# A change to a kernel

A Trainium2 kernel in Tile. Each change is traced through the code before it is run; then its result is given, and at the end why.

## The inputs

From the reference program:

~~~python
kernel_name = 'mk_prb_d1_jaxref_r8_84e0dd'
~~~

The reference program's inputs, by name, type and shape:

~~~text
L0_attn_x: float32 [4, 512, 256]
L0_attn_Wq: float32 [256, 256]
L0_attn_Wk: float32 [64, 256]
L0_attn_Wv: float32 [64, 256]
L0_attn_Wp: float32 [256, 256]
L0_ffn_gate_w: float32 [16, 256]
L0_ffn_w_gate_up: float32 [16, 256, 352]
L0_ffn_w_down: float32 [16, 176, 256]
L0_ffn_shared_gate_up: float32 [256, 704]
L0_ffn_shared_down: float32 [352, 256]
~~~

## The kernel

This version passes the check below.

~~~python
from contextlib import ExitStack
import numpy as np
import concourse.bass as bass
import concourse.tile as tile
from concourse import mybir
from concourse._compat import with_exitstack
from concourse.masks import make_identity, make_upper_triangular
F32 = mybir.dt.float32
I32 = mybir.dt.int32
U32 = mybir.dt.uint32
AF = mybir.ActivationFunctionType
ALU = mybir.AluOpType
AX = mybir.AxisListType
P = 128
B, T, H = 4, 512, 256
NT = T // P
NTT = B * NT
NH = H // P
G, C, D = 4, 4, 16
SLOT = 32
HEADS = G * C + G
NQK = HEADS * D
NV = G * D
E, TOPK, I = 16, 2, 176
IH = I // 2
SI = 2 * I
SK = -(-SI // P)
NPROJ = NQK + NV + E
NB = (B * T * TOPK - E) // P + E
EPS = 1e-5
MASKED = -1e30
@with_exitstack
def tile_attn_moe_block(
    ctx: ExitStack, tc: tile.TileContext, x, w_in, w_p, w_gu, w_d, w_sg, w_su, w_sd, cos, sin, out
):
    nc = tc.nc
    const = ctx.enter_context(tc.tile_pool(name="const", bufs=1))
    sb = ctx.enter_context(tc.tile_pool(name="sb", bufs=2))
    dram = ctx.enter_context(tc.tile_pool(name="dram", bufs=1, space=bass.MemoryType.DRAM))
    psum = ctx.enter_context(tc.tile_pool(name="psum", bufs=7, space=bass.MemoryType.PSUM))
    psum_a = ctx.enter_context(tc.tile_pool(name="psum_a", bufs=1, space=bass.MemoryType.PSUM))
    def bank(name):
        return psum.tile([P, T], F32, tag="bank", name=name)
    xn = []
    for b in range(B):
        t = const.tile([P, NT, H], F32, name=f"xn_{b}")
        nc.sync.dma_start(out=t, in_=x[b].rearrange("(t p) h -> p t h", p=P))
        xn.append(t)
        if b == 0:
            w_in_sb = const.tile([P, NH, NPROJ], F32, name="w_in_sb")
            nc.scalar.dma_start(out=w_in_sb, in_=w_in.rearrange("(c p) n -> p c n", p=P))
    cos_sb = const.tile([P, NT, D], F32, name="cos_sb")
    nc.scalar.dma_start(out=cos_sb, in_=cos.rearrange("(t p) d -> p t d", p=P))
    sin_sb = const.tile([P, NT, D], F32, name="sin_sb")
    nc.scalar.dma_start(out=sin_sb, in_=sin.rearrange("(t p) d -> p t d", p=P))
    zeros = const.tile([P, H], F32, name="zeros")
    nc.vector.memset(zeros, 0.0)
    x_d = dram.tile([NB * P, H], F32, name="x_d")
    y_d = dram.tile([NB * P, H], F32, name="y_d")
    nc.sync.dma_start(
        out=x_d.rearrange("(p k) h -> p k h", p=P),
        in_=zeros.unsqueeze(1).to_broadcast([P, NB, H]),
    )
    w_sg_sb = const.tile([P, NH, SI], F32, name="w_sg_sb")
    nc.sync.dma_start(out=w_sg_sb, in_=w_sg.rearrange("(c p) n -> p c n", p=P))
    w_su_sb = const.tile([P, NH, SI], F32, name="w_su_sb")
    nc.sync.dma_start(out=w_su_sb, in_=w_su.rearrange("(c p) n -> p c n", p=P))
    w_sd_sb = const.tile([P, SK, H], F32, name="w_sd_sb")
    for k in range(SK):
        m = min(P, SI - k * P)
        nc.sync.dma_start(out=w_sd_sb[:m, k, :], in_=w_sd[k * P : k * P + m, :])
    w_p_sb = const.tile([P, NH, H], F32, name="w_p_sb")
    nc.sync.dma_start(out=w_p_sb, in_=w_p.rearrange("c p n -> p c n"))
    w_gu_sb = const.tile([P, NH, E * SI], F32, name="w_gu_sb")
    for c in range(NH):
        nc.sync.dma_start(out=w_gu_sb[:, c, :], in_=w_gu[c * P : (c + 1) * P, :])
    ident = const.tile([P, P], F32, name="ident")
    make_identity(nc, ident)
    before = const.tile([P, P], F32, name="before")
    make_upper_triangular(nc, before, val=1.0, diag=False)
    ones = const.tile([P, P], F32, name="ones")
    nc.gpsimd.memset(ones, 1.0)
    mask = const.tile([P, T], F32, name="mask")
    nc.gpsimd.memset(mask, 0.0)
    nc.gpsimd.affine_select(
        out=mask[:, T - P :],
        in_=mask[:, T - P :],
        compare_op=ALU.is_ge,
        fill=MASKED,
        base=0,
        pattern=[[-1, P]],
        channel_multiplier=1,
    )
    minus_half = const.tile([P, NT], F32, name="minus_half")
    nc.gpsimd.memset(minus_half, -0.5)
    def counted(name, shape, pattern):
        whole = const.tile([P, *shape], I32, name=f"{name}_i")
        nc.gpsimd.iota(whole, pattern=pattern, base=0, channel_multiplier=0)
        t = const.tile([P, *shape], F32, name=name)
        nc.gpsimd.tensor_copy(t, whole)
        return t
    places = counted("places", [E], [[1, E]])
    filled = counted("filled", [E], [[P, E]])
    blocks = counted("blocks", [NB], [[1, NB]])
    earlier = const.tile([P, E, E], F32, name="earlier")
    nc.gpsimd.memset(earlier, 1.0)
    nc.gpsimd.affine_select(
        out=earlier,
        in_=earlier,
        compare_op=ALU.is_gt,
        fill=0.0,
        base=0,
        pattern=[[1, E], [-1, E]],
        channel_multiplier=0,
    )
    qk_pad, v_pad = [], []
    for n in range(3):
        t = const.tile([P, HEADS, SLOT], F32, name=f"qk_pad_{n}")
        nc.gpsimd.memset(t, 0.0)
        nc.gpsimd.memset(t[:, C * G :, D : D + 1], 1.0)
        qk_pad.append(t)
    for n in range(2):
        t = const.tile([P, NT, G, SLOT], F32, name=f"v_pad_{n}")
        nc.gpsimd.memset(t, 0.0)
        nc.gpsimd.memset(t[:, :, :, D : D + 1], 0.5)
        v_pad.append(t)
    xnT = const.tile([P, NH, B * T], F32, name="xnT")
    picks = const.tile([P, TOPK, NTT, E], F32, name="picks")
    share = const.tile([P, TOPK, NTT], F32, name="share")
    rank = psum_a.tile([P, T], F32, tag="av", name="rank")
    def route(b):
        xt = xn[b]
        mv = sb.tile([P, NT, 2], F32, tag="mv", name=f"mv_{b}")
        for t in range(NT):
            st = sb.tile([P, 6], F32, tag="st", name=f"st_{b}_{t}")
            nc.vector.bn_stats(st, xt[:, t, :])
            nc.vector.bn_aggr(mv[:, t, :], st)
        rstd = sb.tile([P, NT], F32, tag="rstd", name=f"rstd_{b}")
        nc.vector.tensor_scalar(rstd, mv[:, :, 1], EPS, None, ALU.add)
        nc.gpsimd.tensor_tensor(rstd, rstd, minus_half, ALU.pow)
        for t in range(NT):
            nc.vector.tensor_scalar(
                xt[:, t, :], xt[:, t, :], mv[:, t, 0:1], rstd[:, t : t + 1], ALU.subtract, ALU.mult
            )
        for c in range(NH):
            tp = bank(f"xnT_ps_{b}_{c}")
            for t in range(NT):
                nc.tensor.transpose(tp[:, t * P : (t + 1) * P], xt[:, t, c * P : (c + 1) * P], ident)
            nc.scalar.copy(xnT[:, c, b * T : (b + 1) * T], tp)
        lg = bank(f"lg_{b}")[:, : NT * E].rearrange("p (t e) -> p t e", e=E)
        for t in range(NT):
            for c in range(NH):
                nc.tensor.matmul(
                    lg[:, t, :],
                    xnT[:, c, b * T + t * P : b * T + (t + 1) * P],
                    w_in_sb[:, c, NQK + NV :],
                    start=(c == 0),
                    stop=(c == NH - 1),
                )
        top = sb.tile([P, NT], F32, tag="top", name=f"top_{b}")
        nc.vector.tensor_reduce(top, lg, AX.X, ALU.max)
        sc = sb.tile([P, NT, E], F32, tag="sc", name=f"sc_{b}")
        nc.vector.tensor_tensor(sc, lg, top.unsqueeze(2).to_broadcast([P, NT, E]), ALU.subtract)
        nc.scalar.activation(sc, sc, AF.Exp)
        den = sb.tile([P, NT], F32, tag="den", name=f"den_{b}")
        nc.vector.tensor_reduce(den, sc, AX.X, ALU.add)
        nc.vector.reciprocal(den, den)
        nc.vector.tensor_tensor(sc, sc, den.unsqueeze(2).to_broadcast([P, NT, E]), ALU.mult)
        best = sb.tile([P, NT, 8], F32, tag="best", name=f"best_{b}")
        place = sb.tile([P, NT, 8], U32, tag="place", name=f"place_{b}")
        for t in range(NT):
            nc.vector.max(best[:, t, :], sc[:, t, :])
            nc.vector.max_index(place[:, t, :], best[:, t, :], sc[:, t, :])
        placed = sb.tile([P, NT, TOPK], F32, tag="placed", name=f"placed_{b}")
        nc.vector.tensor_copy(placed, place[:, :, :TOPK])
        tiles = slice(b * NT, (b + 1) * NT)
        for k in range(TOPK):
            nc.vector.tensor_tensor(
                picks[:, k, tiles, :],
                placed[:, :, k : k + 1].to_broadcast([P, NT, E]),
                places.unsqueeze(1).to_broadcast([P, NT, E]),
                ALU.is_equal,
            )
            nc.vector.tensor_scalar(share[:, k, tiles], best[:, :, k], 0.5, None, ALU.mult)
        both = sb.tile([P, NT, E], F32, tag="both", name=f"both_{b}")
        nc.vector.tensor_tensor(both, picks[:, 0, tiles, :], picks[:, 1, tiles, :], ALU.add)
        nc.tensor.matmul(
            rank[:, b * NT * E : (b + 1) * NT * E],
            before,
            both.rearrange("p t e -> p (t e)"),
            start=(b == 0),
            stop=False,
            skip_group_check=True,
        )
        for t in range(NT):
            n = NTT - (b * NT + t)
            nc.tensor.matmul(
                rank[:, (NTT + 1 - n) * E : (NTT + 1) * E].rearrange("p (n e) -> p n e", e=E),
                ones,
                both[:, t : t + 1, :].to_broadcast([P, n, E]),
                start=False,
                stop=(b == B - 1 and t == NT - 1),
                skip_group_check=True,
            )
    slot = const.tile([P, TOPK, NTT], I32, name="slot")
    owner = const.tile([P, NB], I32, name="owner")
    def dispatch():
        held = sb.tile([P, E, E], F32, tag="held", bufs=1, name="held_0")
        nc.vector.tensor_tensor(
            held,
            rank[:, NTT * E : (NTT + 1) * E].unsqueeze(2).to_broadcast([P, E, E]),
            filled.unsqueeze(1).to_broadcast([P, E, E]),
            ALU.is_gt,
        )
        n_of = sb.tile([P, E], F32, tag="n_of", bufs=1, name="n_of")
        nc.vector.tensor_reduce(n_of, held, AX.X, ALU.add)
        held = sb.tile([P, E, E], F32, tag="held", bufs=1, name="held_1")
        nc.vector.tensor_tensor(
            held, n_of.unsqueeze(1).to_broadcast([P, E, E]), earlier, ALU.mult
        )
        first = sb.tile([P, E], F32, tag="first", bufs=1, name="first")
        nc.vector.tensor_reduce(first, held, AX.X, ALU.add)
        row = sb.tile([P, NTT, E], F32, tag="row", bufs=1, name="row")
        nc.vector.scalar_tensor_tensor(
            out=row,
            in0=first.unsqueeze(1).to_broadcast([P, NTT, E]),
            scalar=float(P),
            in1=rank[:, : NTT * E].rearrange("p (t e) -> p t e", e=E),
            op0=ALU.mult,
            op1=ALU.add,
        )
        own = sb.tile([P, TOPK, NTT, E], F32, tag="b2k", bufs=2, name="own")
        nc.vector.tensor_tensor(
            own.rearrange("p k t e -> p k (t e)"),
            row.rearrange("p t e -> p (t e)").unsqueeze(1).to_broadcast([P, TOPK, NTT * E]),
            picks.rearrange("p k t e -> p k (t e)"),
            ALU.mult,
        )
        slot_f = sb.tile([P, TOPK, NTT], F32, tag="slot_f", bufs=1, name="slot_f")
        nc.vector.tensor_reduce(slot_f, own, AX.X, ALU.add)
        nc.vector.tensor_copy(slot, slot_f)
        for t in range(NTT):
            for k in range(TOPK):
                put = nc.gpsimd.indirect_dma_start(
                    out=x_d,
                    out_offset=bass.IndirectOffsetOnAxis(ap=slot[:, k, t : t + 1], axis=0),
                    in_=xn[t // NT][:, t % NT, :],
                    in_offset=None,
                )
                tc.declare_no_dep(put.ins, group="scatter", reason="all rows are different")
                tc.add_to_no_dep_group("scatter", put.ins)
        last = sb.tile([P, E], F32, tag="last", bufs=1, name="last")
        nc.vector.tensor_tensor(last, first, n_of, ALU.add)
        past = sb.tile([P, NB, E], F32, tag="past", bufs=1, name="past")
        nc.vector.tensor_tensor(
            past,
            last.unsqueeze(1).to_broadcast([P, NB, E]),
            blocks.unsqueeze(2).to_broadcast([P, NB, E]),
            ALU.is_le,
        )
        owner_f = sb.tile([P, NB], F32, tag="owner_f", bufs=1, name="owner_f")
        nc.vector.tensor_reduce(owner_f, past, AX.X, ALU.add)
        nc.vector.tensor_scalar(owner_f, owner_f, float(E - 1), None, ALU.min)
        nc.vector.tensor_copy(owner, owner_f)
    def batch(b):
        return dict(
            b=b, kT=sb.tile([P, T], F32, tag="kT", name=f"kT_{b}"), v=v_pad[b % 2], qk={}, qT={}
        )
    def q_turned(s, i, nm):
        qk = s["qk"][i]
        tq = bank(f"{nm}_ps_{s['b']}_{i}")
        for c in range(C):
            nc.tensor.transpose(
                tq[:, c * P : (c + 1) * P],
                qk[:, c * G : (c + 1) * G, :].rearrange("p g s -> p (g s)"),
                ident,
            )
        qT = sb.tile([P, C, P], F32, tag="qT", bufs=3, name=f"{nm}_{s['b']}_{i}")
        nc.scalar.copy(qT, tq.rearrange("p (c q) -> p c q", c=C))
        s["qT"][i] = qT
    def project(s, t):
        b = s["b"]
        half = D // 2
        pj = bank(f"proj_{b}_{t}")
        for c in range(NH):
            nc.tensor.matmul(
                pj[:, : NQK + NV],
                xnT[:, c, b * T + t * P : b * T + (t + 1) * P],
                w_in_sb[:, c, : NQK + NV],
                start=(c == 0),
                stop=(c == NH - 1),
            )
        heads = pj[:, :NQK].rearrange("p (h d) -> p h d", d=D)
        straight = sb.tile([P, HEADS, D], F32, tag="straight", name=f"straight_{b}_{t}")
        nc.vector.tensor_tensor(
            straight, heads, cos_sb[:, t : t + 1, :].to_broadcast([P, HEADS, D]), ALU.mult
        )
        crossed = sb.tile([P, HEADS, D], F32, tag="crossed", name=f"crossed_{b}_{t}")
        for h in range(2):
            nc.vector.tensor_tensor(
                crossed[:, :, h * half : (h + 1) * half],
                heads[:, :, (1 - h) * half : (2 - h) * half],
                sin_sb[:, t : t + 1, h * half : (h + 1) * half].to_broadcast([P, HEADS, half]),
                ALU.mult,
            )
        nc.scalar.copy(
            s["v"][:, t, :, :D], pj[:, NQK : NQK + NV].rearrange("p (g d) -> p g d", d=D)
        )
        qk = qk_pad[(b * NT + t) % len(qk_pad)]
        nc.vector.tensor_tensor(qk[:, :, :D], straight, crossed, ALU.add)
        s["qk"][t] = qk
        q_turned(s, t, "qT")
        tk = bank(f"kT_ps_{b}_{t}")
        nc.tensor.transpose(tk[:, :P], qk[:, C * G :, :].rearrange("p g s -> p (g s)"), ident)
        nc.scalar.copy(s["kT"][:, t * P : (t + 1) * P], tk[:, :P])
    def maxima(s, i, c):
        b, w = s["b"], (i + 1) * P
        scs = []
        for g in range(G):
            rows = slice(g * SLOT, g * SLOT + D)
            scs.append(bank(f"sc_{b}_{i}_{c}_{g}"))
            nc.tensor.matmul(
                scs[-1][:, :w], s["qT"][i][rows, c, :], s["kT"][rows, :w], start=True, stop=True
            )
        for g in range(G):
            junk = sb.tile([P, T], F32, tag="junk", bufs=1, name=f"junk_{b}_{i}_{c}_{g}")
            nc.vector.tensor_tensor_reduce(
                out=junk[:, :w],
                in0=scs[g][:, :w],
                in1=mask[:, T - w :],
                scale=-1.0,
                scalar=3e38,
                op0=ALU.add,
                op1=ALU.min,
                accum_out=s["qk"][i][:, c * G + g, D : D + 1],
            )
    def weights(s, i, j):
        b = s["b"]
        pr = sb.tile([P, G, T], F32, tag="pr", bufs=3, name=f"pr_{b}_{i}_{j}")
        sts = []
        for g in range(G):
            rows = slice(g * SLOT, g * SLOT + D + 1)
            sts.append(bank(f"st_{b}_{i}_{j}_{g}"))
            nc.tensor.matmul(
                sts[-1],
                s["kT"][rows, j * P : (j + 1) * P],
                s["qT"][i][rows, :, :].rearrange("p c q -> p (c q)"),
                start=True,
                stop=True,
            )
        for g in range(G):
            nc.scalar.activation(pr[:, g, :], sts[g], AF.Exp, scale=1.0 / D**0.5)
        if j == i:
            nc.gpsimd.affine_select(
                out=pr,
                in_=pr,
                compare_op=ALU.is_ge,
                fill=0.0,
                base=0,
                pattern=[[0, G * C], [1, P]],
                channel_multiplier=-1,
            )
        return pr
    def values(s, i, j, pr, start, stop):
        if start:
            s["av"] = psum_a.tile([P, T], F32, tag="av", name=f"av_{s['b']}_{i}")
        for g in range(G):
            nc.tensor.matmul(
                s["av"][g * SLOT : (g + 1) * SLOT, :],
                s["v"][:, j, g, :],
                pr[:, g, :],
                start=start,
                stop=stop,
            )
    def normalise(s, i):
        b = s["b"]
        avs = sb.tile([P, T], F32, tag="b2k", bufs=2, name=f"avs_{b}_{i}")
        nc.scalar.copy(avs, s["av"])
        tp = bank(f"avT_{b}_{i}")
        for c in range(C):
            nc.tensor.transpose(tp[:, c * P : (c + 1) * P], avs[:, c * P : (c + 1) * P], ident)
        sums = tp.rearrange("p (h s) -> p h s", s=SLOT)
        den = sb.tile([P, C * G], F32, tag="pden", name=f"pden_{b}_{i}")
        nc.vector.reciprocal(den, sums[:, :, D])
        attn = sb.tile([P, C * G, D], F32, tag="attn", name=f"attn_{b}_{i}")
        nc.vector.tensor_tensor(
            attn, sums[:, :, :D], den.unsqueeze(2).to_broadcast([P, C * G, D]), ALU.mult
        )
        ta = bank(f"attnT_ps_{b}_{i}")
        flat = attn.rearrange("p h d -> p (h d)")
        for k in range(NH):
            nc.tensor.transpose(ta[:, k * P : (k + 1) * P], flat[:, k * P : (k + 1) * P], ident)
        attnT = sb.tile([P, NH, P], F32, tag="attnT", name=f"attnT_{b}_{i}")
        nc.scalar.copy(attnT.rearrange("p k t -> p (k t)"), ta[:, :H])
        s["attnT"] = attnT
    shared = {}
    def shared_up(b, k):
        m = min(P, SI - k * P)
        if k == 0:
            shared[b] = sb.tile([P, SK, T], F32, tag="hs", bufs=3, name=f"hs_{b}")
        ps = []
        for nm, w in (("g", w_sg_sb), ("u", w_su_sb)):
            ps.append(bank(f"s{nm}_{b}_{k}"))
            for c in range(NH):
                nc.tensor.matmul(
                    ps[-1][:m],
                    w[:, c, k * P : k * P + m],
                    xnT[:, c, b * T : (b + 1) * T],
                    start=(c == 0),
                    stop=(c == NH - 1),
                )
        hs = shared[b][:m, k, :]
        nc.scalar.activation(hs, ps[0][:m], AF.Tanh, scale=0.5)
        nc.vector.scalar_tensor_tensor(
            out=hs, in0=hs, scalar=1.0, in1=ps[0][:m], op0=ALU.add, op1=ALU.mult
        )
        nc.vector.tensor_tensor(hs, hs, ps[1][:m], ALU.mult)
    def collect(s, t):
        b = s["b"]
        o = bank(f"o_{b}_{t}")
        tok = slice(t * P, (t + 1) * P)
        for k in range(SK):
            m = min(P, SI - k * P)
            nc.tensor.matmul(
                o[:, :H], shared[b][:m, k, tok], w_sd_sb[:m, k, :], start=(k == 0), stop=False
            )
        for k in range(NH):
            nc.tensor.matmul(
                o[:, :H], s["attnT"][:, k, :], w_p_sb[:, k, :], start=False, stop=(k == NH - 1)
            )
        xr = sb.tile([P, H], F32, tag="row1", bufs=8, name=f"xr_{b}_{t}")
        nc.sync.dma_start(out=xr, in_=x[b, tok, :])
        nc.vector.scalar_tensor_tensor(
            out=xn[b][:, t, :], in0=o[:, :H], scalar=0.5, in1=xr, op0=ALU.mult, op1=ALU.add
        )
    def rows_in(k):
        xs = sb.tile([P, H], F32, tag="row1", bufs=8, name=f"xs_{k}")
        nc.sync.dma_start(out=xs, in_=x_d[k * P : (k + 1) * P, :])
        wd = sb.tile([IH, 2, H], F32, tag="wd", bufs=3, name=f"wd_{k}")
        e = nc.sync.value_load(owner[0:1, k : k + 1], min_val=0, max_val=E - 1)
        nc.sync.dma_start(out=wd, in_=w_d[bass.ds(e, 1)].rearrange("o p c n -> (o p) c n"))
        tp = bank(f"xsT_ps_{k}")
        for c in range(NH):
            nc.tensor.transpose(tp[:, c * P : (c + 1) * P], xs[:, c * P : (c + 1) * P], ident)
        xsT = sb.tile([P, NH, P], F32, tag="xsT", name=f"xsT_{k}")
        nc.scalar.copy(xsT.rearrange("p c t -> p (c t)"), tp[:, :H])
        return dict(k=k, xsT=xsT, wd=wd)
    def up(m):
        k = m["k"]
        e = nc.tensor.value_load(owner[0:1, k : k + 1], min_val=0, max_val=E - 1)
        gu = bank(f"gu_{k}")
        for c in range(NH):
            nc.tensor.matmul(
                gu[:, :SI],
                m["xsT"][:, c, :],
                w_gu_sb[:, c, bass.ds(e * SI, SI)],
                start=(c == 0),
                stop=(c == NH - 1),
            )
        h = sb.tile([P, I], F32, tag="h", name=f"h_{k}")
        nc.scalar.activation(h, gu[:, :I], AF.Tanh, scale=0.5)
        nc.vector.scalar_tensor_tensor(
            out=h, in0=h, scalar=1.0, in1=gu[:, :I], op0=ALU.add, op1=ALU.mult
        )
        nc.vector.tensor_tensor(h, h, gu[:, I:SI], ALU.mult)
        m["h"] = h
    def turn(m):
        k = m["k"]
        tp = bank(f"hT_ps_{k}")
        for c in range(2):
            nc.tensor.transpose(tp[:IH, c * P : (c + 1) * P], m["h"][:, c * IH : (c + 1) * IH], ident)
        hT = sb.tile([IH, 2, P], F32, tag="hT", name=f"hT_{k}")
        nc.vector.tensor_copy(hT.rearrange("p c t -> p (c t)"), tp[:IH, : 2 * P])
        m["hT"] = hT
    def down(m):
        k = m["k"]
        y = bank(f"y_{k}")
        for c in range(2):
            nc.tensor.matmul(
                y[:, :H], m["hT"][:, c, :], m["wd"][:, c, :], start=(c == 0), stop=(c == 1)
            )
        ys = sb.tile([P, H], F32, tag="ys", bufs=3, name=f"ys_{k}")
        nc.scalar.copy(ys, y[:, :H])
        nc.scalar.dma_start(out=y_d[k * P : (k + 1) * P, :], in_=ys)
    def combine(t):
        b, i = t // NT, t % NT
        got = []
        for k in range(TOPK):
            yt = sb.tile([P, H], F32, tag="row1", bufs=8, name=f"yt_{t}_{k}")
            nc.gpsimd.indirect_dma_start(
                out=yt,
                out_offset=None,
                in_=y_d,
                in_offset=bass.IndirectOffsetOnAxis(ap=slot[:, k, t : t + 1], axis=0),
            )
            got.append(yt)
        o = sb.tile([P, H], F32, tag="ys", bufs=3, name=f"o_sb_{t}")
        nc.vector.scalar_tensor_tensor(
            out=o, in0=got[0], scalar=share[:, 0, t : t + 1], in1=xn[b][:, i, :], op0=ALU.mult, op1=ALU.add
        )
        nc.vector.scalar_tensor_tensor(
            out=o, in0=got[1], scalar=share[:, 1, t : t + 1], in1=o, op0=ALU.mult, op1=ALU.add
        )
        nc.sync.dma_start(out=out[b, i * P : (i + 1) * P, :], in_=o)
    def attention(b):
        s = batch(b)
        for i in range(NT):
            project(s, i)
            yield 2
            for c in range(C):
                maxima(s, i, c)
                yield 1
            q_turned(s, i, "qmT")
            tiles = [i, *range(i)]
            prs = {}
            done = 0
            for n, j in enumerate(tiles):
                prs[j] = weights(s, i, j)
                if n >= 2:
                    values(s, i, tiles[n - 1], prs[tiles[n - 1]], n == 2, False)
                    done += 1
                yield 2
            if i > 0:
                values(s, i, tiles[-1], prs[tiles[-1]], i == 1, False)
            values(s, i, i, prs[i], i == 0, True)
            yield 2
            normalise(s, i)
            collect(s, i)
            yield 3
    def experts():
        live = {}
        for k in range(NB + 3):
            if k < NB:
                live[k] = rows_in(k)
            if 0 <= k - 1 < NB:
                up(live[k - 1])
            if 0 <= k - 2 < NB:
                turn(live[k - 2])
            if 0 <= k - 3 < NB:
                down(live.pop(k - 3))
            yield 1
            if k % 8 == 7 and k // 8 < SK:
                shared_up(B - 1, k // 8)
                yield 1
    def shared_ups(b):
        for k in range(SK):
            shared_up(b, k)
            yield 1
    def chain(*streams):
        for stream in streams:
            yield from stream
    def together(a, a_total, d, d_total):
        done_a = done_d = 0
        for weight in a:
            done_a += weight
            while done_d * a_total < done_a * d_total:
                step = next(d, None)
                if step is None:
                    break
                done_d += step
        for _ in d:
            pass
    per_batch = sum(2 + C + 2 * (i + 1) + 2 + 3 for i in range(NT))
    for b in range(B):
        route(b)
    dispatch()
    together(attention(0), per_batch, chain(shared_ups(0), shared_ups(1), shared_ups(2)), 3 * SK + 6)
    together(
        chain(attention(1), attention(2), attention(3)),
        3 * per_batch,
        experts(),
        int((NB + 3 + SK) * 1.1),
    )
    for t in range(NTT):
        combine(t)
def _rotation():
    half = D // 2
    inv = (np.float32(1.0) / np.float32(10000.0) ** (np.arange(half, dtype=np.float32) / np.float32(half)))
    ang = np.arange(T, dtype=np.float32)[:, None] * inv.astype(np.float32)[None, :]
    c, s = np.cos(ang), np.sin(ang)
    return np.concatenate([c, c], 1).astype(np.float32), np.concatenate([-s, s], 1).astype(np.float32)
def kernel(**inputs):
    import concourse.bacc as bacc
    from concourse.bass_utils import run_bass_kernel_spmd
    a = {k.removeprefix("L0_"): np.asarray(v) for k, v in inputs.items()}
    wq = a["attn_Wq"].reshape(G, C, D, H).transpose(3, 1, 0, 2).reshape(H, G * C * D)
    w_in = np.concatenate([wq, a["attn_Wk"].T, a["attn_Wv"].T, a["ffn_gate_w"].T], axis=1)
    w_p = a["attn_Wp"].reshape(H, G, C, D).transpose(2, 1, 3, 0).reshape(NH, P, H)
    cos, sin = _rotation()
    arrays = {
        "x": a["attn_x"],
        "w_in": w_in,
        "w_p": w_p,
        "w_gu": a["ffn_w_gate_up"].transpose(1, 0, 2).reshape(H, E * SI),
        "w_d": a["ffn_w_down"].reshape(E, 2, IH, H).transpose(0, 2, 1, 3),
        "w_sg": a["ffn_shared_gate_up"][:, :SI],
        "w_su": a["ffn_shared_gate_up"][:, SI:],
        "w_sd": a["ffn_shared_down"],
        "cos": cos,
        "sin": sin,
    }
    arrays = {f"in_{k}": np.ascontiguousarray(v) for k, v in arrays.items()}
    nc = bacc.Bacc("TRN2", target_bir_lowering=False, num_devices=1)
    args = [
        nc.dram_tensor(k, v.shape, mybir.dt.from_np(v.dtype), kind="ExternalInput").ap()
        for k, v in arrays.items()
    ]
    out = nc.dram_tensor("out", (B, T, H), F32, kind="ExternalOutput").ap()
    with tile.TileContext(nc) as tc:
        tile_attn_moe_block(tc, *args, out)
    r = run_bass_kernel_spmd(nc, [arrays], core_ids=[0])
    return r.results[0]["out"]
~~~

## The check

Each version is built for the chip and then run in the instruction-level simulator with its race detector on. The run must end, and the outputs must be finite and agree with the reference within bounds. A version can fail by a data race, a semaphore race, a deadlock, NaN or inf, wrong values, a read of memory that it has not written, or a refusal by the build. The simulator fills memory that was never written with NaN and refuses most reads of bytes that still belong to an earlier tile. Tile gives a tile its slot at its first write; tiles of one tag take their slots in the order in which the code first writes them, while other ready work may be reordered; a deadlock over slots is found when the kernel is built.

## Change 1, to the kernel above

~~~diff
--- before.py
+++ after.py
@@ -26,6 +26,7 @@
 SI = 2 * I
 SK = -(-SI // P)
 NPROJ = NQK + NV + E
+ROW = H + 2
 NB = (B * T * TOPK - E) // P + E
 EPS = 1e-5
 MASKED = -1e30
@@ -43,8 +44,8 @@
         return psum.tile([P, T], F32, tag="bank", name=name)
     xn = []
     for b in range(B):
-        t = const.tile([P, NT, H], F32, name=f"xn_{b}")
-        nc.sync.dma_start(out=t, in_=x[b].rearrange("(t p) h -> p t h", p=P))
+        t = const.tile([P, NT, ROW], F32, name=f"xn_{b}")
+        nc.sync.dma_start(out=t[:, :, :H], in_=x[b].rearrange("(t p) h -> p t h", p=P))
         xn.append(t)
         if b == 0:
             w_in_sb = const.tile([P, NH, NPROJ], F32, name="w_in_sb")
@@ -53,14 +54,22 @@
     nc.scalar.dma_start(out=cos_sb, in_=cos.rearrange("(t p) d -> p t d", p=P))
     sin_sb = const.tile([P, NT, D], F32, name="sin_sb")
     nc.scalar.dma_start(out=sin_sb, in_=sin.rearrange("(t p) d -> p t d", p=P))
-    zeros = const.tile([P, H], F32, name="zeros")
-    nc.vector.memset(zeros, 0.0)
-    x_d = dram.tile([NB * P, H], F32, name="x_d")
-    y_d = dram.tile([NB * P, H], F32, name="y_d")
+    unused = const.tile([P, ROW], F32, name="unused")
+    nc.vector.memset(unused, 0.0)
+    nc.gpsimd.iota(
+        unused[:, H : H + 1].bitcast(I32),
+        pattern=[[0, 1]],
+        base=TOPK * NTT * P,
+        channel_multiplier=1,
+    )
+    x_d = dram.tile([NB * P, ROW], F32, name="x_d")
+    y_d = dram.tile([(TOPK * NTT + 1) * P, H], F32, name="y_d")
     nc.sync.dma_start(
-        out=x_d.rearrange("(p k) h -> p k h", p=P),
-        in_=zeros.unsqueeze(1).to_broadcast([P, NB, H]),
+        out=x_d.rearrange("(k p) h -> p k h", p=P),
+        in_=unused.unsqueeze(1).to_broadcast([P, NB, ROW]),
     )
+    goal = const.tile([P, TOPK, NTT], I32, name="goal")
+    nc.gpsimd.iota(goal, pattern=[[P, TOPK * NTT]], base=0, channel_multiplier=1)
     w_sg_sb = const.tile([P, NH, SI], F32, name="w_sg_sb")
     nc.sync.dma_start(out=w_sg_sb, in_=w_sg.rearrange("(c p) n -> p c n", p=P))
     w_su_sb = const.tile([P, NH, SI], F32, name="w_su_sb")
@@ -91,6 +100,17 @@
         pattern=[[-1, P]],
         channel_multiplier=1,
     )
+    ceiling = const.tile([P, P], F32, name="ceiling")
+    nc.gpsimd.memset(ceiling, 3e38)
+    nc.gpsimd.affine_select(
+        out=ceiling,
+        in_=ceiling,
+        compare_op=ALU.is_ge,
+        fill=0.0,
+        base=0,
+        pattern=[[1, P]],
+        channel_multiplier=-1,
+    )
     minus_half = const.tile([P, NT], F32, name="minus_half")
     nc.gpsimd.memset(minus_half, -0.5)
     def counted(name, shape, pattern):
@@ -114,7 +134,7 @@
         channel_multiplier=0,
     )
     qk_pad, v_pad = [], []
-    for n in range(3):
+    for n in range(2):
         t = const.tile([P, HEADS, SLOT], F32, name=f"qk_pad_{n}")
         nc.gpsimd.memset(t, 0.0)
         nc.gpsimd.memset(t[:, C * G :, D : D + 1], 1.0)
@@ -133,14 +153,22 @@
         mv = sb.tile([P, NT, 2], F32, tag="mv", name=f"mv_{b}")
         for t in range(NT):
             st = sb.tile([P, 6], F32, tag="st", name=f"st_{b}_{t}")
-            nc.vector.bn_stats(st, xt[:, t, :])
+            nc.vector.bn_stats(st, xt[:, t, :H])
             nc.vector.bn_aggr(mv[:, t, :], st)
         rstd = sb.tile([P, NT], F32, tag="rstd", name=f"rstd_{b}")
         nc.vector.tensor_scalar(rstd, mv[:, :, 1], EPS, None, ALU.add)
         nc.gpsimd.tensor_tensor(rstd, rstd, minus_half, ALU.pow)
+        shift = sb.tile([P, NT], F32, tag="shift", name=f"shift_{b}")
+        nc.vector.scalar_tensor_tensor(
+            out=shift, in0=mv[:, :, 0], scalar=-1.0, in1=rstd, op0=ALU.mult, op1=ALU.mult
+        )
         for t in range(NT):
-            nc.vector.tensor_scalar(
-                xt[:, t, :], xt[:, t, :], mv[:, t, 0:1], rstd[:, t : t + 1], ALU.subtract, ALU.mult
+            nc.scalar.activation(
+                xt[:, t, :H],
+                xt[:, t, :H],
+                AF.Identity,
+                bias=shift[:, t : t + 1],
+                scale=rstd[:, t : t + 1],
             )
         for c in range(NH):
             tp = bank(f"xnT_ps_{b}_{c}")
@@ -205,7 +233,8 @@
     slot = const.tile([P, TOPK, NTT], I32, name="slot")
     owner = const.tile([P, NB], I32, name="owner")
     def dispatch():
-        held = sb.tile([P, E, E], F32, tag="held", bufs=1, name="held_0")
+        room = sb.tile([P, G * T], F32, tag="pr", bufs=3, name="room")
+        held = room[:, : E * E].rearrange("p (a e) -> p a e", e=E)
         nc.vector.tensor_tensor(
             held,
             rank[:, NTT * E : (NTT + 1) * E].unsqueeze(2).to_broadcast([P, E, E]),
@@ -214,13 +243,13 @@
         )
         n_of = sb.tile([P, E], F32, tag="n_of", bufs=1, name="n_of")
         nc.vector.tensor_reduce(n_of, held, AX.X, ALU.add)
-        held = sb.tile([P, E, E], F32, tag="held", bufs=1, name="held_1")
+        held = room[:, E * E : 2 * E * E].rearrange("p (a e) -> p a e", e=E)
         nc.vector.tensor_tensor(
             held, n_of.unsqueeze(1).to_broadcast([P, E, E]), earlier, ALU.mult
         )
         first = sb.tile([P, E], F32, tag="first", bufs=1, name="first")
         nc.vector.tensor_reduce(first, held, AX.X, ALU.add)
-        row = sb.tile([P, NTT, E], F32, tag="row", bufs=1, name="row")
+        row = room[:, 2 * E * E : 3 * E * E].rearrange("p (t e) -> p t e", e=E)
         nc.vector.scalar_tensor_tensor(
             out=row,
             in0=first.unsqueeze(1).to_broadcast([P, NTT, E]),
@@ -239,19 +268,24 @@
         slot_f = sb.tile([P, TOPK, NTT], F32, tag="slot_f", bufs=1, name="slot_f")
         nc.vector.tensor_reduce(slot_f, own, AX.X, ALU.add)
         nc.vector.tensor_copy(slot, slot_f)
-        for t in range(NTT):
-            for k in range(TOPK):
+        for b, k in ((0, 0), (1, 0), (0, 1), (1, 1), (2, 0), (3, 0), (2, 1), (3, 1)):
+            tiles = slice(b * NT, (b + 1) * NT)
+            nc.vector.tensor_copy(xn[b][:, :, H].bitcast(I32), goal[:, k, tiles])
+            nc.vector.tensor_copy(xn[b][:, :, H + 1], share[:, k, tiles])
+            for t in range(NT):
                 put = nc.gpsimd.indirect_dma_start(
                     out=x_d,
-                    out_offset=bass.IndirectOffsetOnAxis(ap=slot[:, k, t : t + 1], axis=0),
-                    in_=xn[t // NT][:, t % NT, :],
+                    out_offset=bass.IndirectOffsetOnAxis(
+                        ap=slot[:, k, b * NT + t : b * NT + t + 1], axis=0
+                    ),
+                    in_=xn[b][:, t, :],
                     in_offset=None,
                 )
                 tc.declare_no_dep(put.ins, group="scatter", reason="all rows are different")
                 tc.add_to_no_dep_group("scatter", put.ins)
         last = sb.tile([P, E], F32, tag="last", bufs=1, name="last")
         nc.vector.tensor_tensor(last, first, n_of, ALU.add)
-        past = sb.tile([P, NB, E], F32, tag="past", bufs=1, name="past")
+        past = room[:, 3 * E * E : 3 * E * E + NB * E].rearrange("p (n e) -> p n e", e=E)
         nc.vector.tensor_tensor(
             past,
             last.unsqueeze(1).to_broadcast([P, NB, E]),
@@ -264,7 +298,7 @@
         nc.vector.tensor_copy(owner, owner_f)
     def batch(b):
         return dict(
-            b=b, kT=sb.tile([P, T], F32, tag="kT", name=f"kT_{b}"), v=v_pad[b % 2], qk={}, qT={}
+            b=b, kT=sb.tile([P, T], F32, tag="kT", name=f"kT_{b}"), v=v_pad[b % 2], qk={}, qT={}, attnT={}
         )
     def q_turned(s, i, nm):
         qk = s["qk"][i]
@@ -275,7 +309,7 @@
                 qk[:, c * G : (c + 1) * G, :].rearrange("p g s -> p (g s)"),
                 ident,
             )
-        qT = sb.tile([P, C, P], F32, tag="qT", bufs=3, name=f"{nm}_{s['b']}_{i}")
+        qT = sb.tile([P, C, P], F32, tag="qT", bufs=4, name=f"{nm}_{s['b']}_{i}")
         nc.scalar.copy(qT, tq.rearrange("p (c q) -> p c q", c=C))
         s["qT"][i] = qT
     def project(s, t):
@@ -291,11 +325,11 @@
                 stop=(c == NH - 1),
             )
         heads = pj[:, :NQK].rearrange("p (h d) -> p h d", d=D)
-        straight = sb.tile([P, HEADS, D], F32, tag="straight", name=f"straight_{b}_{t}")
+        straight = sb.tile([P, HEADS, D], F32, tag="straight", bufs=1, name=f"straight_{b}_{t}")
         nc.vector.tensor_tensor(
             straight, heads, cos_sb[:, t : t + 1, :].to_broadcast([P, HEADS, D]), ALU.mult
         )
-        crossed = sb.tile([P, HEADS, D], F32, tag="crossed", name=f"crossed_{b}_{t}")
+        crossed = sb.tile([P, HEADS, D], F32, tag="crossed", bufs=1, name=f"crossed_{b}_{t}")
         for h in range(2):
             nc.vector.tensor_tensor(
                 crossed[:, :, h * half : (h + 1) * half],
@@ -309,6 +343,8 @@
         qk = qk_pad[(b * NT + t) % len(qk_pad)]
         nc.vector.tensor_tensor(qk[:, :, :D], straight, crossed, ALU.add)
         s["qk"][t] = qk
+    def turned(s, t):
+        b, qk = s["b"], s["qk"][t]
         q_turned(s, t, "qT")
         tk = bank(f"kT_ps_{b}_{t}")
         nc.tensor.transpose(tk[:, :P], qk[:, C * G :, :].rearrange("p g s -> p (g s)"), ident)
@@ -350,7 +386,15 @@
             )
         for g in range(G):
             nc.scalar.activation(pr[:, g, :], sts[g], AF.Exp, scale=1.0 / D**0.5)
-        if j == i:
+        if j == i and b == 0:
+            for g in range(G):
+                nc.vector.tensor_tensor(
+                    pr[:, g, :].rearrange("p (c q) -> p c q", c=C),
+                    pr[:, g, :].rearrange("p (c q) -> p c q", c=C),
+                    ceiling.unsqueeze(1).to_broadcast([P, C, P]),
+                    ALU.min,
+                )
+        elif j == i:
             nc.gpsimd.affine_select(
                 out=pr,
                 in_=pr,
@@ -386,35 +430,44 @@
         nc.vector.tensor_tensor(
             attn, sums[:, :, :D], den.unsqueeze(2).to_broadcast([P, C * G, D]), ALU.mult
         )
+        s["attn"] = attn
+    def across(s, i):
+        b, attn = s["b"], s["attn"]
         ta = bank(f"attnT_ps_{b}_{i}")
         flat = attn.rearrange("p h d -> p (h d)")
         for k in range(NH):
             nc.tensor.transpose(ta[:, k * P : (k + 1) * P], flat[:, k * P : (k + 1) * P], ident)
-        attnT = sb.tile([P, NH, P], F32, tag="attnT", name=f"attnT_{b}_{i}")
+        attnT = sb.tile([P, NH, P], F32, tag="attnT", bufs=4, name=f"attnT_{b}_{i}")
         nc.scalar.copy(attnT.rearrange("p k t -> p (k t)"), ta[:, :H])
-        s["attnT"] = attnT
+        s["attnT"][i] = attnT
     shared = {}
-    def shared_up(b, k):
+    def shared_gate(b, k):
         m = min(P, SI - k * P)
         if k == 0:
             shared[b] = sb.tile([P, SK, T], F32, tag="hs", bufs=3, name=f"hs_{b}")
-        ps = []
-        for nm, w in (("g", w_sg_sb), ("u", w_su_sb)):
-            ps.append(bank(f"s{nm}_{b}_{k}"))
-            for c in range(NH):
-                nc.tensor.matmul(
-                    ps[-1][:m],
-                    w[:, c, k * P : k * P + m],
-                    xnT[:, c, b * T : (b + 1) * T],
-                    start=(c == 0),
-                    stop=(c == NH - 1),
-                )
+        ps = shared_half(b, k, "g", w_sg_sb)
         hs = shared[b][:m, k, :]
-        nc.scalar.activation(hs, ps[0][:m], AF.Tanh, scale=0.5)
+        nc.scalar.activation(hs, ps[:m], AF.Tanh, scale=0.5)
         nc.vector.scalar_tensor_tensor(
-            out=hs, in0=hs, scalar=1.0, in1=ps[0][:m], op0=ALU.add, op1=ALU.mult
-        )
-        nc.vector.tensor_tensor(hs, hs, ps[1][:m], ALU.mult)
+            out=hs, in0=hs, scalar=1.0, in1=ps[:m], op0=ALU.add, op1=ALU.mult
+        )
+    def shared_up(b, k):
+        m = min(P, SI - k * P)
+        ps = shared_half(b, k, "u", w_su_sb)
+        hs = shared[b][:m, k, :]
+        nc.vector.tensor_tensor(hs, hs, ps[:m], ALU.mult)
+    def shared_half(b, k, nm, w):
+        m = min(P, SI - k * P)
+        ps = bank(f"s{nm}_{b}_{k}")
+        for c in range(NH):
+            nc.tensor.matmul(
+                ps[:m],
+                w[:, c, k * P : k * P + m],
+                xnT[:, c, b * T : (b + 1) * T],
+                start=(c == 0),
+                stop=(c == NH - 1),
+            )
+        return ps
     def collect(s, t):
         b = s["b"]
         o = bank(f"o_{b}_{t}")
@@ -426,25 +479,28 @@
             )
         for k in range(NH):
             nc.tensor.matmul(
-                o[:, :H], s["attnT"][:, k, :], w_p_sb[:, k, :], start=False, stop=(k == NH - 1)
-            )
-        xr = sb.tile([P, H], F32, tag="row1", bufs=8, name=f"xr_{b}_{t}")
+                o[:, :H], s["attnT"][t][:, k, :], w_p_sb[:, k, :], start=False, stop=(k == NH - 1)
+            )
+        xr = sb.tile([P, H], F32, tag="xr", bufs=2, name=f"xr_{b}_{t}")
         nc.sync.dma_start(out=xr, in_=x[b, tok, :])
         nc.vector.scalar_tensor_tensor(
-            out=xn[b][:, t, :], in0=o[:, :H], scalar=0.5, in1=xr, op0=ALU.mult, op1=ALU.add
+            out=xn[b][:, t, :H], in0=o[:, :H], scalar=0.5, in1=xr, op0=ALU.mult, op1=ALU.add
         )
     def rows_in(k):
-        xs = sb.tile([P, H], F32, tag="row1", bufs=8, name=f"xs_{k}")
+        xs = sb.tile([P, ROW], F32, tag="xs", bufs=6, name=f"xs_{k}")
         nc.sync.dma_start(out=xs, in_=x_d[k * P : (k + 1) * P, :])
         wd = sb.tile([IH, 2, H], F32, tag="wd", bufs=3, name=f"wd_{k}")
         e = nc.sync.value_load(owner[0:1, k : k + 1], min_val=0, max_val=E - 1)
         nc.sync.dma_start(out=wd, in_=w_d[bass.ds(e, 1)].rearrange("o p c n -> (o p) c n"))
+        return dict(k=k, xs=xs, wd=wd)
+    def rows_turned(m):
+        k, xs = m["k"], m["xs"]
         tp = bank(f"xsT_ps_{k}")
         for c in range(NH):
             nc.tensor.transpose(tp[:, c * P : (c + 1) * P], xs[:, c * P : (c + 1) * P], ident)
         xsT = sb.tile([P, NH, P], F32, tag="xsT", name=f"xsT_{k}")
         nc.scalar.copy(xsT.rearrange("p c t -> p (c t)"), tp[:, :H])
-        return dict(k=k, xsT=xsT, wd=wd)
+        m["xsT"] = xsT
     def up(m):
         k = m["k"]
         e = nc.tensor.value_load(owner[0:1, k : k + 1], min_val=0, max_val=E - 1)
@@ -470,7 +526,7 @@
         for c in range(2):
             nc.tensor.transpose(tp[:IH, c * P : (c + 1) * P], m["h"][:, c * IH : (c + 1) * IH], ident)
         hT = sb.tile([IH, 2, P], F32, tag="hT", name=f"hT_{k}")
-        nc.vector.tensor_copy(hT.rearrange("p c t -> p (c t)"), tp[:IH, : 2 * P])
+        nc.scalar.copy(hT.rearrange("p c t -> p (c t)"), tp[:IH, : 2 * P])
         m["hT"] = hT
     def down(m):
         k = m["k"]
@@ -479,100 +535,115 @@
             nc.tensor.matmul(
                 y[:, :H], m["hT"][:, c, :], m["wd"][:, c, :], start=(c == 0), stop=(c == 1)
             )
-        ys = sb.tile([P, H], F32, tag="ys", bufs=3, name=f"ys_{k}")
-        nc.scalar.copy(ys, y[:, :H])
-        nc.scalar.dma_start(out=y_d[k * P : (k + 1) * P, :], in_=ys)
+        ys = sb.tile([P, H], F32, tag="ys", bufs=4, name=f"ys_{k}")
+        nc.scalar.activation(ys, y[:, :H], AF.Copy, scale=m["xs"][:, H + 1 : H + 2])
+        put = nc.gpsimd.indirect_dma_start(
+            out=y_d,
+            out_offset=bass.IndirectOffsetOnAxis(ap=m["xs"][:, H : H + 1].bitcast(I32), axis=0),
+            in_=ys,
+            in_offset=None,
+        )
+        tc.declare_no_dep(put.ins, group="results", reason="all rows are different")
+        tc.add_to_no_dep_group("results", put.ins)
     def combine(t):
         b, i = t // NT, t % NT
-        got = []
-        for k in range(TOPK):
-            yt = sb.tile([P, H], F32, tag="row1", bufs=8, name=f"yt_{t}_{k}")
-            nc.gpsimd.indirect_dma_start(
-                out=yt,
-                out_offset=None,
-                in_=y_d,
-                in_offset=bass.IndirectOffsetOnAxis(ap=slot[:, k, t : t + 1], axis=0),
-            )
-            got.append(yt)
-        o = sb.tile([P, H], F32, tag="ys", bufs=3, name=f"o_sb_{t}")
-        nc.vector.scalar_tensor_tensor(
-            out=o, in0=got[0], scalar=share[:, 0, t : t + 1], in1=xn[b][:, i, :], op0=ALU.mult, op1=ALU.add
-        )
-        nc.vector.scalar_tensor_tensor(
-            out=o, in0=got[1], scalar=share[:, 1, t : t + 1], in1=o, op0=ALU.mult, op1=ALU.add
-        )
+        yt = sb.tile([P, TOPK, H], F32, tag="yt", bufs=2, name=f"yt_{t}")
+        nc.sync.dma_start(
+            out=yt,
+            in_=y_d[: TOPK * NTT * P].rearrange("(k t p) h -> t p k h", k=TOPK, p=P)[t],
+        )
+        o = sb.tile([P, H], F32, tag="ys", bufs=4, name=f"o_sb_{t}")
+        nc.vector.tensor_tensor(o, yt[:, 0, :], yt[:, 1, :], ALU.add)
+        nc.vector.tensor_tensor(o, o, xn[b][:, i, :H], ALU.add)
         nc.sync.dma_start(out=out[b, i * P : (i + 1) * P, :], in_=o)
-    def attention(b):
-        s = batch(b)
-        for i in range(NT):
-            project(s, i)
-            yield 2
-            for c in range(C):
-                maxima(s, i, c)
-                yield 1
-            q_turned(s, i, "qmT")
-            tiles = [i, *range(i)]
-            prs = {}
-            done = 0
-            for n, j in enumerate(tiles):
-                prs[j] = weights(s, i, j)
-                if n >= 2:
-                    values(s, i, tiles[n - 1], prs[tiles[n - 1]], n == 2, False)
-                    done += 1
-                yield 2
-            if i > 0:
-                values(s, i, tiles[-1], prs[tiles[-1]], i == 1, False)
-            values(s, i, i, prs[i], i == 0, True)
-            yield 2
-            normalise(s, i)
-            collect(s, i)
-            yield 3
-    def experts():
-        live = {}
-        for k in range(NB + 3):
-            if k < NB:
-                live[k] = rows_in(k)
-            if 0 <= k - 1 < NB:
-                up(live[k - 1])
-            if 0 <= k - 2 < NB:
-                turn(live[k - 2])
-            if 0 <= k - 3 < NB:
-                down(live.pop(k - 3))
-            yield 1
-            if k % 8 == 7 and k // 8 < SK:
-                shared_up(B - 1, k // 8)
-                yield 1
-    def shared_ups(b):
-        for k in range(SK):
-            shared_up(b, k)
-            yield 1
-    def chain(*streams):
-        for stream in streams:
-            yield from stream
-    def together(a, a_total, d, d_total):
-        done_a = done_d = 0
-        for weight in a:
-            done_a += weight
-            while done_d * a_total < done_a * d_total:
-                step = next(d, None)
-                if step is None:
-                    break
-                done_d += step
-        for _ in d:
-            pass
-    per_batch = sum(2 + C + 2 * (i + 1) + 2 + 3 for i in range(NT))
     for b in range(B):
         route(b)
     dispatch()
-    together(attention(0), per_batch, chain(shared_ups(0), shared_ups(1), shared_ups(2)), 3 * SK + 6)
-    together(
-        chain(attention(1), attention(2), attention(3)),
-        3 * per_batch,
-        experts(),
-        int((NB + 3 + SK) * 1.1),
-    )
-    for t in range(NTT):
-        combine(t)
+    N_SLOTS = NTT * C
+    AFTER = 14
+    late = 12
+    early, mid, end = {}, {}, {}
+    def at(when, slot, what, *args):
+        when.setdefault(slot, []).append((what, args))
+    state = [batch(0)]
+    def of(n):
+        while len(state) <= n // NT:
+            state.append(batch(len(state)))
+        return state[n // NT]
+    def do_project(n):
+        project(of(n), n % NT)
+    def do_turned(n):
+        turned(of(n), n % NT)
+    def do_qm(n):
+        q_turned(of(n), n % NT, "qmT")
+    prs = {}
+    def do_weights(n, j):
+        prs[n, j] = weights(of(n), n % NT, j)
+    def do_values(n, j, start, stop):
+        values(of(n), n % NT, j, prs.pop((n, j)), start, stop)
+    def do_normalise(n):
+        normalise(of(n), n % NT)
+    def do_across(n):
+        across(of(n), n % NT)
+    def do_collect(n):
+        collect(of(n), n % NT)
+    for n in range(NTT):
+        i = n % NT
+        first = n * C
+        if n > 0:
+            at(mid, first - 3, do_project, n)
+            at(mid, first - 1, do_turned, n)
+        at(early, first + C, do_qm, n)
+        for q, j in enumerate([i, *range(i)]):
+            at(end, first + C + 1 + q, do_weights, n, j)
+            if q > 0:
+                at(mid, first + C + 2 + q, do_values, n, j, q == 1, False)
+        summed = first + C + 3 + i
+        at(mid, summed, do_values, n, i, i == 0, True)
+        at(mid, summed + 1, do_normalise, n)
+        at(mid, summed + 2, do_across, n)
+        at(mid, max(summed + 3, late + n), do_collect, n)
+    blocks_of = {}
+    for k in range(NB):
+        blocks_of[late + k] = k
+    shares = [(b, k) for b in range(3) for k in range(SK)]
+    shared_of = {2 + n: w for n, w in enumerate(shares)}
+    shared_of |= {27 + 4 * k: (3, k) for k in range(SK)}
+    live = {}
+    with tc.manual_schedule(
+        engines={mybir.EngineType.PE, mybir.EngineType.DVE, mybir.EngineType.Activation}
+    ):
+        do_project(0)
+        do_turned(0)
+        for n in range(N_SLOTS + AFTER):
+            k = blocks_of.get(n)
+            ahead = blocks_of.get(n + 2)
+            if ahead is not None:
+                live[ahead] = rows_in(ahead)
+            if k is not None:
+                up(live[k])
+            if n in shared_of:
+                shared_gate(*shared_of[n])
+            if n < N_SLOTS:
+                maxima(of(n // C), n // C % NT, n % C)
+            for what, args in early.get(n, ()):
+                what(*args)
+            if k is not None and k - 1 in live:
+                down(live.pop(k - 1))
+            elif k is None and blocks_of.get(n - 1) is not None:
+                down(live.pop(blocks_of[n - 1]))
+            if n + 1 in blocks_of:
+                rows_turned(live[blocks_of[n + 1]])
+            for what, args in mid.get(n, ()):
+                what(*args)
+            for what, args in end.get(n, ()):
+                what(*args)
+            if n in shared_of:
+                shared_up(*shared_of[n])
+            if k is not None:
+                turn(live[k])
+        for t in range(NTT):
+            combine(t)
 def _rotation():
     half = D // 2
     inv = (np.float32(1.0) / np.float32(10000.0) ** (np.arange(half, dtype=np.float32) / np.float32(half)))
~~~

### Trace

1. The hunks, in order:
- `ROW = 258`. `xn` becomes [P,4,258] and is loaded into `:H`.
- `unused` replaces `zeros`, with int 4096+p in column H. `x_d` is [47·128,258], filled as "(k p)". `y_d` has 33·128 rows. `goal` is new.
- `ceiling` is new; `qk_pad` goes 3→2.
- `route`: new tag `shift`, normalising on ScalarE.
- `dispatch`: `held`, `row`, `past` become views of `room` (tag `pr`). The scatter carries goal and share in columns H, H+1.
- `qT` bufs 4; `straight`, `crossed` bufs 1; `turned` split off.
- `weights`: VectorE min with `ceiling` for b=0.
- `across` split off, `attnT` bufs 4; the shared expert is split in two.
- `xr`(2), `xs`(6), `yt`(2) replace `row1`(8); `ys` bufs 4; the `hT` copy moves to ScalarE.
- `down` scales by share and scatters into `y_d` in no-dep group "results". `combine` loads plainly.
- A slot table under `tc.manual_schedule` replaces the generators.

2. SBUF bytes per partition, each tile rounded to 32.
- const: xn 16512, w_in 3200, cos/sin 512, unused 1056, goal 128, w_sg/w_su 5632, w_sd 3072, w_p 2048, w_gu 45056, ident/before/ones 1536, mask 2048, ceiling 512, minus_half 32, counted 640, earlier 1024, qk_pad 5120, v_pad 4096, xnT 16384, picks 2048, share/slot/owner 448. Sum 111104.
- sb: route tags 1984, dispatch 512, b2k 4096, pr 24576, kT 4096, qT 8192, straight/crossed 2560, junk 2048, pden 128, attn 2048, attnT 4096, hs 18432, xr 2048, xs 6336, wd 6144, xsT 2048, h 1408, hT 2048, ys 4096, yt 4096. Sum 100992.
- Total 212096. The Trainium skill, SBUF — State Buffer, gives about 208 KiB usable. The total fits by about 700 bytes and is 96 above the old one.

3. Are columns H, H+1 written before they are read? The two `tensor_copy` lines precede each batch's four scatters. The k=1 copies rewrite columns that the k=0 scatters read; the copies are outside group "scatter", so Tile orders them. All other readers of `xn` use `:H`. Goal values stay below 4224, exact in fp32. `room` views end at 768+47·16 = 1520, inside 2048.

4. Indices. `goal[p,k,t] = 128·(16k+t)+p` matches "(k t p) h". Each token and pick has one `x_d` row, so `y_d` rows 0..4095 are each written once. `share` = 0.5·best is now applied in `down` and not in `combine`: the same product. `ceiling` is 3e38 where q−p ≥ 0 and 0 elsewhere, so the min zeroes what the select zeroed.

5. Attention timetable for tile n, with first = 4n: project 4n−3, turned 4n−1, maxima 4n..4n+3, qm 4n+4, weights 4n+5+q, last values 4n+7+i, normalise 4n+8+i, across 4n+9+i.
- `qk_pad[n%2]`: tile n−2 is last read by qm at 4n−4, one slot before project(n).
- `qT`: at slot 4n+8, qmT(n), qT(n+2) and qmT(n+1) are live, 3 of 4.
- `pr`: the diagonal tile plus one other, 2 of 3; `room` ends with `dispatch`.
- `av` (bufs 1): normalise(3) and the starting values(4) both fall in slot 23. The n loop appends normalise(3) first, so the bank is freed in time.
- Last tile: collect(15) at 73, below 78.

6. Shared expert. Batches 0–2 run at slots 2..10, and collect(0) is at 12. `hs_3` is first written at 27; `hs_0` is last read by collect(3) at 25. Batch 3 finishes at 35 and collect(12) is at 58. Three slots suffice.

7. Expert blocks, NB = 31+16 = 47. Block k: rows_in at k+10, rows_turned k+11, up and turn k+12, down k+13; down(46) runs at 59 through the `elif`. Does `wd` (bufs 3) deadlock with four tiles named at once? The `wd` load of block k+3 waits for down(k). Ahead of down(k) in that slot stand up(k+1), shared_gate, maxima and qm, none of which reads that load, so the wait ends. PSUM `bank`: at most four are filled before their readers are issued, against seven. No cycle appears.

8. Engines and operands. `activation` takes [P,1] SBUF bias and scale; ScalarE reads PSUM for `hT` and `ys`; GpSimd touches only SBUF and DRAM. The checks inside `manual_schedule` are not among the printed lines.

9. The result scatters. Is "all rows are different" true for group "results"?
- Every `x_d` row k·128+p that no token fills keeps `unused`, whose column H is `base=TOPK * NTT * P` plus p, that is 4096+p for every block k.
- `down(k)` takes `m["xs"][:, H : H + 1]` as the destination row. Inside one DMA the indices are unique.
- Across DMAs they repeat: 47·128 − 4096 = 1920 padding rows map onto 128 spare rows of `y_d`.
- Padding fills the tail of each expert's last block, so partition 127 is padding unless the count is a multiple of 128. Experts average 256 rows, two or three blocks each. Neighbouring experts' last blocks therefore lie two or three apart, and both write row 4223. Any wholly empty trailing blocks write rows 4096..4223 back to back.

10. What orders put(k) and put(k+2)? `tc.declare_no_dep(put.ins, group="results", ...)` removes Tile's write-after-write edge. The `ys` ring makes the write of `ys_{k+4}` wait for a freed slot, which orders puts about four apart; `xs` with six slots is looser. The Trainium skill, DMA: Bandwidth & Descriptors, states that sharing a queue or engine does not order two DMAs and that only a wait on the completion semaphore does. No printed line makes put(k+1), put(k+2) or put(k+3) wait for put(k). These are unordered writes to the same DRAM bytes. The old "scatter" group differs, since its rows are truly distinct, and the old `down` wrote disjoint blocks.

11. After the finding: the spare rows receive y·0, and `combine` reads only `y_d[: TOPK * NTT * P]`, so the output values would be right. `yt` and `o_sb` are read right after their writes.

12. Weighing. Space fits narrowly, the timetable closes every slot question, and the arithmetic matches. The one open fault is the unordered pair of scatters onto the spare rows of `y_d`. It should be met during the expert blocks, when the padding rows of two nearby blocks are first in flight together. Whether the detector exempts a declared no-dep group, the Trainium skill does not say, which leaves room for a pass. A refusal for space ranks lower. The forecast is a data race in DRAM.

Verdict before the run: it fails with a data race (chance of passing: 40 in 100).

### Result

The version failed with a data race.

~~~text
RaceCondition: Single-core race (core 0)
WRITE(y_d_87) without proper synchronization with prior op WRITE(y_d_87) that updates DMASW1_49 to 80, but this WRITE only waited on DMASW1_49 >= 64. Both are SDMA packets (numbered per (queue, engine) ring, over the whole run, in the order their producers registered them): prior is packet #33 on SWDGE queue 0 (qPoolDynamic) engine 15; current is packet #36 on SWDGE queue 0 (qPoolDynamic) engine 15: same ring (engine 15), but no packet from #33 up to (not including) #36 carries DMB or WB, and a bit on the later packet itself orders nothing before it. Remedy: DMB or WB on the earlier packet (or [cut]
Prior Instruction I-1297 :  PL DMACopy wait:S[Activation_49]>=82 out=[dt.float32@y_d_87_set:[[256, 4224], [1, 256]]] in=[dt.float32@ys_1_1293_set:[[256, 128], [1, 256]], dt.int32@xs_1_1019_set+256:[[258, 128], [1, 1]], R[Pool_last_index_1295]] queue=qPoolDynamic mode=Copy oob_is_err=True cce_op=AluOpType.bypass single_packet=False ant_dge_precooked=False  update:S[DMASW1_49]+=16
Current Instruction I-1552 :  PL DMACopy wait:S[Activation_49]>=106 out=[dt.float32@y_d_87_set:[[256, 4224], [1, 256]]] in=[dt.float32@ys_4_1548_set:[[256, 128], [1, 256]], dt.int32@xs_4_1245_set+256:[[258, 128], [1, 1]], R[Pool_last_index_1550]] queue=qPoolDynamic mode=Copy oob_is_err=True cce_op=AluOpType.bypass single_packet=False ant_dge_precooked=False  update:S[DMASW4_49]+=16
~~~

## Trying a fix

Steps 9 and 10 found this. I-1297, from `ys_1`, brings DMASW1_49 to 80; I-1552, from `ys_4`, waited only for 64. Packets #33 and #36 are unordered writes to `y_d_87`. The remedy text is cut. The false "results" declaration must go, restoring completion waits.

~~~diff
--- before.py
+++ after.py
@@ -538,5 +538,5 @@
         ys = sb.tile([P, H], F32, tag="ys", bufs=4, name=f"ys_{k}")
         nc.scalar.activation(ys, y[:, :H], AF.Copy, scale=m["xs"][:, H + 1 : H + 2])
-        put = nc.gpsimd.indirect_dma_start(
+        nc.gpsimd.indirect_dma_start(
             out=y_d,
             out_offset=bass.IndirectOffsetOnAxis(ap=m["xs"][:, H : H + 1].bitcast(I32), axis=0),
@@ -544,6 +544,4 @@
             in_offset=None,
         )
-        tc.declare_no_dep(put.ins, group="results", reason="all rows are different")
-        tc.add_to_no_dep_group("results", put.ins)
     def combine(t):
         b, i = t // NT, t % NT
~~~

Without the declaration Tile sees overlapping writes to `y_d` and makes each result scatter wait for the previous one. Each scatter waits only for an earlier one, so the new edges close no cycle; `ys` and `xs` slots are merely held longer. No space is added. A second fault hidden behind the first, perhaps in `combine` or the slot table, is the main remaining risk. A pass is likely. Chance of passing: 84 in 100.

The patched version passed the check.

The pass confirms that restoring Tile's edges between the result scatters cures the reported race; the patched version was not run on a chip. It orders more than needed: writes of distinct token rows now wait as well, so the overlap that the "results" group allowed is given up. Giving every padding row of `x_d` its own destination row in a larger `y_d` is another place to mend, untested here.

## Why change 1 failed

The rule that decides the case is in the message and in the Trainium skill, DMA: Bandwidth & Descriptors: a shared ring alone does not order a write after an earlier write, and the ordering that a kernel author has is the completion semaphore. Before the change, `down` needed no such wait, because its plain DMAs wrote disjoint blocks of `y_d`.

By the code only the checker objects: colliding rows are scaled by share 0, and `combine` never reads them. On a chip: not run.

The trace in hindsight. Step 9 found the shared spare rows and step 10 the missing order; its claim that `ys` orders puts about four apart fits the reported pair, blocks 1 and 4, which are three apart. The result settles the doubt of step 12: the detector reports unordered writes inside a declared no-dep group. The runs also show that the build accepted the 212096 bytes of step 2, counted against an approximate limit, and that the `manual_schedule` checks left open in step 8 did not refuse the version. The patched version leaves SBUF unchanged, and its pass means that the check finds no second fault behind the first. Step 9's block spacing rested on average counts, not on the drawn inputs.

To carry over. When indirect scatters are put in a no-dep group, check that destination indices are distinct across all DMAs of the group, padding rows included. A dump row shared between blocks is an unordered write unless a completion wait separates the DMAs.
